# Graph transformer layer: edge aggregation, linear attention, top-2 expert feed-forward

A Trainium2 kernel in raw Bass, and a series of changes to it. Each change is traced through the code, then its result is given.

The kernel first sorts the edges into buckets by the tile that they add into, then gathers rows into `RING` and adds them into `X` through selection matmuls, six columns to a `hand`. Beside those hands, one phase projects queries, keys and values pair by pair and sums the key-value products, and a second phase applies the attention, the two norms and the mixing MLP to each pair. The last phase normalises all 25 tiles, routes on their mean, picks two experts and runs the feed-forward in blocks of 256 rows with operands split into high and low f32r parts. Each engine runs its own program, and named semaphores with explicit counts order every hand-over of SBUF buffers and of the eight PSUM banks. On the vector engine, `Chain` counts the increments of `dve_step` to order dependent instructions of that engine.

## The inputs

The reference program's inputs, by name, type and shape:

~~~text
x: float32 [3125, 256]
src: int32 [53125]
dst: int32 [53125]
edge_weight: float32 [53125]
L0_gnn_W: float32 [256, 256]
L0_gnn_b: float32 [256]
L0_mix_Wqkv: float32 [768, 256]
L0_mix_ln1_g: float32 [256]
L0_mix_ln1_b: float32 [256]
L0_mix_W1: float32 [256, 256]
L0_mix_b1: float32 [256]
L0_mix_W2: float32 [256, 256]
L0_mix_b2: float32 [256]
L0_mix_ln2_g: float32 [256]
L0_mix_ln2_b: float32 [256]
L0_ffn_Wr: float32 [256, 8]
L0_ffn_br: float32 [8]
L0_ffn_W1: float32 [8, 256, 512]
L0_ffn_b1: float32 [8, 512]
L0_ffn_W2: float32 [8, 512, 256]
L0_ffn_b2: float32 [8, 256]
L0_ffn_gamma: float32 [256]
L0_ffn_beta: float32 [256]
~~~

## The kernel

This version passes the check below. Parts that the changes do not touch are left out, as marked.

~~~python
import concourse.bass as bass
from concourse import mybir
from contextlib import ExitStack, contextmanager
def gps_layer_program(nc, x, row, col, weight, gnn_wT, gnn_b, qkv_wT, ln1_g, ln1_b, mix_w1T, mix_b1,
                      mix_w2T, mix_b2, ln2_g, ln2_b, router_w, router_b, exp_w1, exp_b1, exp_w2, exp_b2,
                      ffn_g, ffn_b, out, xg_dram):
    f32, bf16, i32, u32 = mybir.dt.float32, mybir.dt.bfloat16, mybir.dt.int32, mybir.dt.uint32
    f32r = mybir.dt.float32r
    ALU, ACT, AX = mybir.AluOpType, mybir.ActivationFunctionType, mybir.AxisListType
    P = 128
    N, C = out.shape
    TILES = x.shape[0] // P
    PAIRS = TILES // 2
    LAST = N - (TILES - 1) * P
    H, HD = 8, C // 8
    HH = H // 2
    CC = C // P
    EPS_ATTN, EPS_LN = 1e-6, 1e-5
    NE, FF = exp_w1.shape[0], exp_w1.shape[2]
    FJ = FF // P
    TOPK = 2
    CAPACITY = float(-(-N * 5 // (4 * NE)))
    EK = row.shape[1]
    GC = 13
    NG = EK // GC
    LC = 64
    assert NG * GC == EK and NG % 4 == 0 and TILES + GC + (TILES * (P - 1)) // P <= LC
    HAND = 6
    HANDS = 3
    RC = HANDS * HAND
    ROUNDS = 2 * PAIRS
    COLS = -(-(EK + TILES - 1) // HAND) * HAND
    TAIL = COLS // HAND - ROUNDS * HANDS
    assert TAIL == 2 and COLS <= 512
    VE = P + HH
    NH = TOPK * FJ
    BLK = 2 * P
    UPS = 4
    NBLK = N // BLK
    EARLY = PAIRS // 2
    assert NBLK == PAIRS and NBLK % 2 == 0 and NH == 8
    ctx = ExitStack()
    with ctx:
        def sb(name, shape, dt=f32):
            return scope.enter_context(nc.sbuf_tensor(name, shape, dt))
        def sem(name):
            return ctx.enter_context(nc.semaphore(name))
        scope = ctx
        X = sb("X", [P, TILES * C])
        XN = sb("XN", [P, TILES * C])
        XS = sb("XS", [P, 2, C])
        ST = sb("ST", [P, TILES * 6])
        MV = sb("MV", [P, TILES, 2])
        SD = sb("SD", [P, TILES])
        RS = sb("RS", [P, TILES])
        NM = sb("NM", [P, TILES])
        ROWC = sb("ROWC", [P, 5, C])
# ... lines 58 to 68 left out
        RW = sb("RW", [P, CC, NE])
        RB = sb("RB", [1, NE])
# ... lines 71 to 73 left out
        XT = sb("XT", [P, CC, 2, P])
        XGS = sb("XGS", [P, 2, 2, C])
        QKVW = sb("QKVW", [P, CC, 3 * C])
        GW = sb("GW", [P, CC, C])
# ... lines 78 to 81 left out
        GNB = sb("GNB", [P, C])
# ... lines 83 to 87 left out
        SW = sb("SW", [P, COLS])
        SPI = sb("SPI", [P, COLS], i32)
        SLI = sb("SLI", [P, COLS], i32)
        SLO = sb("SLO", [P, COLS])
        SIX = sb("SIX", [P, COLS], i32)
        BID = sb("BID", [1, ROUNDS + 1, -(-RC // 4) * 4], i32)
        VX = sb("VX", [P, 2, CC, VE])
        scope = ctx.enter_context(ExitStack())
        EROW = sb("EROW", [P, EK], i32)
        ECOL = sb("ECOL", [P, EK], i32)
        EW = sb("EW", [P, EK])
        EBI = sb("EBI", [P, EK], i32)
        EBF = sb("EBF", [P, EK], bf16)
        ELO = sb("ELO", [P, EK], i32)
        EPCI = sb("EPCI", [P, EK], i32)
        EPC = sb("EPC", [P, EK])
        SLOT = sb("SLOT", [P, EK])
        SLOTI = EBI
        TMPI = sb("TMPI", [P, EK], i32)
        LANE = sb("LANE", [P, EK])
        LCOL = sb("LCOL", [P, EK])
        JMAP = sb("JMAP", [P, NG])
        JPAIR = sb("JPAIR", [P, NG // 2])
        sort_scope = scope
        scope = ctx.enter_context(ExitStack())
        RESTART = sb("RESTART", [P, EK], bf16)
        OH = sb("OH", [P, TILES, EK], bf16)
        SC = sb("SC", [P, TILES, EK], bf16)
        NT = TILES * NG
        CNT = sb("CNT", [P, TILES, NG])
        Q1 = sb("Q1", [P, TILES, NG])
        Q0 = sb("Q0", [P, TILES, NG])
        RSB = sb("RSB", [P, TILES, NG])
        Q1I = sb("Q1I", [P, TILES, NG], i32)
        Q0I = sb("Q0I", [P, TILES, NG], i32)
        QLI = sb("QLI", [P, TILES, NG], i32)
        F0, F1 = Q0, Q1
        TCH = sb("TCH", [P, NG, TILES])
        LINC = sb("LINC", [P, NG, TILES])
        LOFF = sb("LOFF", [P, NG, TILES])
        RSG = sb("RSG", [P, NG, TILES])
        TAB0 = sb("TAB0", [P, NG, TILES], bf16)
        TAB1 = sb("TAB1", [P, NG, TILES], bf16)
        DC = sb("DC", [P, NG, TILES])
        DD = LINC
        NBI = sb("NBI", [P, TILES], i32)
        NBF = sb("NBF", [P, TILES])
        CBI = sb("CBI", [P, TILES])
        CB = sb("CB", [P, TILES])
        CBD = sb("CBD", [P, TILES])
        CBP = sb("CBP", [P, 1])
        CMP = sb("CMP", [P, COLS])
        PRD = sb("PRD", [P, 2, TILES, GC])
        scope.close()
        scope = sort_scope
        LH = sb("LH", [P, 4, GC, LC])
        AS = sb("AS", [P, 4, GC, P])
        OI = sb("OI", [P, 4, GC, P])
        LD = sb("LD", [P, GC, P])
        GSW = sb("GSW", [P, 2, P])
        GSP = sb("GSP", [P, 2, P])
        OJ = sb("OJ", [P, 2, COLS])
        scope.close()
        scope = until_ffn
        QT = sb("QT", [P, CC, TILES * P])
        RING = sb("RING", [P, RC, C])
        SEL = sb("SEL", [P, HAND, P])
        NK = sb("NK", [P, 2, C])
        EXK = sb("EXK", [P, 2, C])
        KS = sb("KS", [P, 2, C])
        NQ = sb("NQ", [P, CC, 2 * P])
        QR = sb("QR", [P, CC, 2 * P])
        KR = sb("KR", [P, 2, C])
        EQ = sb("EQ", [P, CC, 2 * P])
        KVM = sb("KVM", [P, CC, VE])
        QS = sb("QS", [P, 2, CC, P])
        DEN = sb("DEN", [P, 2, H])
        RZ = sb("RZ", [P, 2, H])
        TX = sb("TX", [P, 2, C])
        TN = sb("TN", [P, 2, C])
        NM2 = sb("NM2", [P, 2])
        ST2 = sb("ST2", [P, 2, 2, 6])
        MV2 = sb("MV2", [P, 2, 2, 2])
        SD2 = sb("SD2", [P, 2, 2])
        RS2 = sb("RS2", [P, 2, 2])
        HS = sb("HS", [P, CC, 2, P])
        apart = sb("apart", [P, 400])
        FB1A = sb("FB1A", [P, NE, FJ])
        FW1A = sb("FW1A", [P, NE, CC, FF])
        scope.close()
        scope = ctx
        QH = sb("QH", [P, CC, TILES * P], f32r)
        QL = sb("QL", [P, CC, TILES * P], f32r)
        NMS = sb("NMS", [P, 1])
        MEAN = sb("MEAN", [P, CC])
        R = sb("R", [1, 12, NE])
        RI = sb("RI", [1, NE], u32)
        WB = sb("WB", [P, TOPK])
        W1H = sb("W1H", [P, TOPK, CC, FF], f32r)
        W1L = sb("W1L", [P, TOPK, CC, FF], f32r)
        W2H = sb("W2H", [P, NH, C], f32r)
        W2L = sb("W2L", [P, NH, C], f32r)
        FB1 = sb("FB1", [P, TOPK, FJ])
        FB2 = sb("FB2", [P, TOPK, C])
        B2C = sb("B2C", [P, C])
        HF = sb("HF", [P, UPS, BLK])
        Y = sb("Y", [P, 2, C])
        YN = sb("YN", [P, 2, C])
        YO = sb("YO", [P, 2, C])
# ... lines 197 to 202 left out
        HFH = sb("HFH", [P, 2, NH, BLK], f32r)
        HFL = sb("HFL", [P, 2, NH, BLK], f32r)
        bank = [ctx.enter_context(nc.psum_tensor(f"bank{n}", [P, 512], f32)) for n in range(8)]
# ... lines 206 to 284 left out
        f_xn = sem("f_xn")
        f_tp = sem("f_tp")
        f_qh = sem("f_qh")
        f_ql = sem("f_ql")
        nm_summed = sem("nm_summed")
        mean_done = sem("mean_done")
        mean_col = sem("mean_col")
        logits_done = sem("logits_done")
        r_shift = sem("r_shift")
        r_exp = sem("r_exp")
        topi_ready = sem("topi_ready")
        topw_ready = sem("topw_ready")
        wb_done = sem("wb_done")
        up_in = sem("up_in")
        down_in = sem("down_in")
# ... lines 300 to 314 left out
        WEIGHTS_IN = 16 * 14
        block = ctx.enter_context(nc.Block())
        def tile(t):
            return bass.ds(t * C, C)
        def toks(t, n=P):
            return bass.ds(t * P, n)
        BATCHES = ((0, 6), (6, 14), (14, 22), (22, TILES))
        AHEAD = 8
        def turned_tile(t):
            return bank[t if t < 4 else 6 + t % 2][:, 0:C]
        def batch_of(t):
            return next(n for n, (lo, hi) in enumerate(BATCHES) if lo <= t < hi)
        def with_block(b):
            return [t for t in (AHEAD + 2 * b, AHEAD + 2 * b + 1) if t < TILES]
        iota_ps, ew_ps = bank[4][:, 0:P], bank[5][:, 0:EK]
        def first_of(i):
            return isinstance(i, int) and i == 0
        def per_chunk(m, i, s, n):
            return m[:, bass.ds((4 * i + s) * GC, GC)].rearrange("p (k o) -> p k o", o=1).to_broadcast([P, GC, n])
        def per_row(n):
            return iota_ps[:, 0:n].rearrange("p (o m) -> p o m", o=1).to_broadcast([P, GC, n])
        class Chain:
            def __init__(self, eng, s):
                self.eng, self.s, self.n, self.local = eng, s, 0, 0
            def mark(self, ins):
                ins.then_inc(self.s, 1)
                self.n = self.n + 1
                self.local += 1
            def settle(self):
                self.eng.wait_ge(self.s, self.n)
            def link(self, ins):
                self.mark(ins)
                self.settle()
            @contextmanager
            def loop(self, trips, per, first=0):
                base = self.n
                with self.eng.Fori(first, first + trips) as i:
                    self.n, self.local = i * per + (base - first * per), 0
                    yield i
                    assert self.local == per, (self.local, per)
                self.n = base + trips * per
        @block.sync
        def _(sp):
# ... lines 358 to 383 left out
            sp.wait_ge(slots_ready, 1)
            sp.dma_start(FB1A[:, :, :], exp_b1.rearrange("e p j -> p e j")).then_inc(up_in, 16)
            for e in range(NE):
                sp.wait_ge(chunk_mm[0], (e + 1) * RC)
# ... lines 388 to 390 left out
            for e, v in enumerate(chosen):
                sp.dma_start(FW2[:, e * FJ:(e + 1) * FJ, :], exp_w2[bass.ds(v, 1), :, :].rearrange("e (j p) d -> p (e j) d", p=P)).then_inc(down_in, 16)
            for e, v in enumerate(chosen):
                sp.dma_start(FB2[:, e, :], exp_b2[bass.ds(v, 1), :].to_broadcast([P, C])).then_inc(b2_in, 16)
# ... lines 395 to 490 left out
        def _(act):
# ... lines 492 to 525 left out
            def lanes(i, s):
# ... lines 527 to 531 left out
                chain.link(ins)
                act.activation(OI[:, s, :, :], LD[:, :, :], ACT.Relu, scale=-1.0, bias=ones[:, 0:1]).then_inc(oi_ready[s], 1)
            def evacuate(i, j):
                act.wait_ge(placed[j], i)
# ... lines 536 to 540 left out
                ins.then_inc(gs_ready[j], 1)
            def sort_step(i, before=True):
                lanes(i, 0)
                if before:
# ... lines 545 to 554 left out
            def loop_a(i, slots):
                for s in slots:
                    act.wait_ge(a_tp[s], i)
                    act.copy(XS[:, s, :], XN[:, tile(2 * i + s)]).then_inc(a_xs[s], 1)
                for s in slots:
                    act.wait_ge(a_tp[s], i + 1)
                    act.wait_ge(q_done, i)
                    act.copy(XT[:, :, s, :], bank[s][:, 0:C].rearrange("p (c n) -> p c n", n=P)).then_inc(a_xt[s], 1)
                for s in slots:
                    act.wait_ge(kv_done[s], i + 1)
                    act.wait_ge(ks_ready[s], i)
                    act.activation(NK[:, s, :], bank[2 + s][:, 0:C], ACT.Relu, scale=-1.0).then_inc(nk_ready[s], 1)
                    act.activation(KR[:, s, :], bank[2 + s][:, 0:C], ACT.Relu)
                    act.wait_ge(kvacc_done[s], i)
                    act.copy(VX[:, s, :, 0:P], bank[2 + s][:, C:2 * C].rearrange("p (c n) -> p c n", n=P)).then_inc(vx_ready[s], 1)
                    act.wait_ge(nk_ready[s], i + 1)
                    act.activation(EXK[:, s, :], NK[:, s, :], ACT.Exp, scale=-1.0).then_inc(ek_ready[s], 1)
                n = len(slots) * P
                q = bank[5][:, :].rearrange("p (c n) -> p c n", c=CC)[:, :, 0:n]
                act.wait_ge(q_done, i + 1)
                act.wait_ge(qt_ready, i)
                act.activation(NQ[:, :, 0:n], q, ACT.Relu, scale=-1.0).then_inc(nq_ready, 1)
                act.activation(QR[:, :, 0:n], q, ACT.Relu)
                act.wait_ge(nq_ready, i + 1)
                act.activation(EQ[:, :, 0:n], NQ[:, :, 0:n], ACT.Exp, scale=-1.0).then_inc(eq_ready, 1)
            with act.Fori(0, PAIRS) as i:
                loop_a(i, (0, 1))
            loop_a(PAIRS, (0,))
            def b_query(i, slots):
                for s in slots:
                    act.wait_ge(t_done[s], i)
                    act.wait_ge(qt_ready, PAIRS + 1)
                    act.copy(QS[:, s, :, :], QT[:, :, toks(2 * i + s)]).then_inc(qs_ready[s], 1)
            def b_std(i, slots, m, var, sd):
                act.wait_ge(var, i + 1)
                act.activation(SD2[:, m, 0:len(slots)], MV2[:, m, 0:len(slots), 1], ACT.Sqrt, bias=eps_ln[:, 0:1]).then_inc(sd, 1)
            def b_normalise(i, slots):
                act.wait_ge(nm1, i + 1)
                act.wait_ge(x1tp, i)
                for s in slots:
                    act.activation(XS[:, s, :], TX[:, s, :], ACT.Identity, bias=NM2[:, s:s + 1],
                                   scale=RS2[:, 0, s:s + 1]).then_inc(x1_ready[s], 1)
            def b_hidden(i, slots):
                n = len(slots) * P
                act.wait_ge(x1tp, i + 1)
                for s in range(2):
                    act.wait_ge(y_done[s], i)
                turned = bank[0][:, 0:len(slots) * C].rearrange("p (s c n) -> p s c n", n=P, c=CC)
                for c in range(CC):
                    act.activation(XT[:, c, 0:len(slots), :], turned[:, :, c, :], ACT.Identity,
                                   bias=L1B[:, c:c + 1], scale=L1G[:, c:c + 1]).then_inc(x1t, 1)
                act.wait_ge(h_done, i + 1)
                for c in range(CC):
                    ins = act.activation(HS[:, c, 0:len(slots), :],
                                         bank[5][:, c * 2 * P:c * 2 * P + n].rearrange("p (s n) -> p s n", n=P),
                                         ACT.Gelu, bias=B1C[:, c:c + 1])
                    ins.then_inc(hs_ready, 1)
# ... lines 612 to 614 left out
            b_normalise(0, (0, 1))
            b_hidden(0, (0, 1))
            b_query(2, (0, 1))
            b_std(1, (0, 1), 0, var1, sd1)
            b_normalise(1, (0, 1))
            b_hidden(1, (0, 1))
            with act.Fori(2, PAIRS - 1) as i:
                b_query(i + 1, (0, 1))
                b_std(i, (0, 1), 0, var1, sd1)
                b_std(i - 2, (0, 1), 1, var2, sd2)
                b_normalise(i, (0, 1))
                b_hidden(i, (0, 1))
            b_query(PAIRS, (0,))
# ... lines 628 to 635 left out
            b_hidden(PAIRS, (0,))
            def ffn_deviation(n):
                lo, hi = BATCHES[n]
                act.wait_ge(f_var, n + 1)
                act.activation(SD[:, lo:hi], MV[:, lo:hi, 1], ACT.Sqrt, bias=eps_ln[:, 0:1]).then_inc(f_sd, 1)
            def ffn_normalise(ts):
                for t in ts:
                    act.wait_ge(f_rstd, batch_of(t) + 1)
                    act.activation(XN[:, tile(t)], X[:, tile(t)], ACT.Identity, bias=NM[:, t:t + 1],
                                   scale=RS[:, t:t + 1]).then_inc(f_xn, 1)
            def ffn_high(ts):
                for t in ts:
                    act.wait_ge(f_tp, t + 1)
                    act.copy(QH[:, :, toks(t)], turned_tile(t).rearrange("p (c n) -> p c n", n=P)).then_inc(f_qh, 1)
            def router_exp(n, width):
                act.wait_ge(r_shift, n + 1)
                act.activation(R[0:1, 11, 0:width], R[0:1, 10, 0:width], ACT.Exp).then_inc(r_exp, 1)
            ffn_deviation(0)
            b_std(PAIRS, (0,), 1, var2, sd2)
            ffn_normalise(range(0, 6))
            ffn_deviation(1)
            ffn_high(range(0, 4))
            ffn_normalise(range(6, 8))
            ffn_deviation(2)
            ffn_normalise(range(8, 10))
            ffn_high(range(4, 6))
            ffn_deviation(3)
            act.activation(R[0:1, 1, 4:5], zeros[0:1, 0:1], ACT.Exp)
            ffn_high(range(6, 8))
            ffn_normalise(range(10, 12))
            router_exp(0, NE)
            router_exp(1, NE)
            router_exp(2, TOPK)
            act.activation(R[0:1, 1, 5:6], zeros[0:1, 0:1], ACT.Gelu)
            act.wait_ge(fb1_ready, 1)
            def hidden(b, ns, width=BLK):
                par = b % 2
                for n in ns:
                    s = n % UPS
                    act.wait_ge(up_done, b * NH + (n + 1))
                    if b or n >= UPS:
                        act.wait_ge(hl_ready, b * NH + (n + 1 - UPS))
                    if n == 0 and b >= 2:
                        act.wait_ge(down_done[0], b - 1)
                        act.wait_ge(down_done[1], b - 1)
                    for into in (HF[:, s, 0:width], HFH[:, par, n, 0:width]):
                        ins = act.activation(into, bank[s][:, 0:width], ACT.Gelu, bias=FB1[:, n // FJ, n % FJ:n % FJ + 1])
                    ins.then_inc(gelu_done, 1)
            for b in range(NBLK + 1):
                ffn_normalise(with_block(b))
                hidden(b, range(NH), BLK if b < NBLK else P)
                ffn_high(with_block(b))
        @block.vector
        def _(dve):
            chain = Chain(dve, dve_step)
            V = nc.vector
            def bcast(ap, shape):
                return ap.to_broadcast(shape)
            def settle_for_aggr():
                chain.settle()
# ... lines 696 to 707 left out
            UN = 5
# ... lines 709 to 751 left out
            HB = TILES // 2
# ... lines 753 to 862 left out
            def targets(r, cols=RC):
                _, base = nc.values_load_multi_w_load_instructions(
                    BID[0:1, bass.ds(r, 1), 0:cols].rearrange("p a c -> p (a c)"), engines=[mybir.EngineType.DVE],
                    min_val=0, max_val=(TILES - 1) * C,
                    skip_runtime_bounds_check_because="BID counts the buckets whose first column is at or before the "
                    "column, less one: the first bucket starts at column 0, so it lies in 0 .. TILES - 1, times C")
                return base
# ... lines 870 to 880 left out
            def hand(base, r, h, ks=range(HAND), final=False):
                for k in ks:
                    add(base, r, h, k)
                    if not final:
                        select(r, h + 1, k)
# ... lines 886 to 888 left out
            def a_feature(i, slots):
                for s in slots:
                    dve.wait_ge(ek_ready[s], i + 1)
                    dve.wait_ge(kvacc_done[s], i)
                    V.tensor_tensor(KS[:, s, :], KR[:, s, :], EXK[:, s, :], ALU.add).then_inc(ks_ready[s], 1)
                n = len(slots) * P
                dve.wait_ge(eq_ready, i + 1)
                V.tensor_tensor(QT[:, :, toks(2 * i, n)], QR[:, :, 0:n], EQ[:, :, 0:n], ALU.add).then_inc(qt_ready, 1)
            with dve.Fori(0, PAIRS) as i:
                base = targets(i)
                hand(base, i, 0)
                hand(base, i, 1)
                a_feature(i, (0, 1))
                hand(base, i, 2)
            base = targets(PAIRS)
# ... lines 904 to 921 left out
            def b_attend(i, slots):
                per_s = lambda f: [lambda s=s: f(s) for s in slots]
                for s in slots:
                    dve.wait_ge(t_done[s], i + 1)
                    dve.wait_ge(x1_ready[s], i)
                ps = lambda s: bank[1 + s][:, 0:CC * VE].rearrange("p (c n) -> p c n", n=VE)
                links([
                    per_s(lambda s: V.tensor_scalar(DEN[:, s, :].rearrange("p (c h) -> p c h", c=CC), ps(s)[:, :, P:VE], EPS_ATTN, None, ALU.add)),
                    per_s(lambda s: V.reciprocal(RZ[:, s, :], DEN[:, s, :])),
                    [lambda s=s, c=c: V.tensor_tensor(
                        TX[:, s, c * P:(c + 1) * P].rearrange("p (h d) -> p h d", d=HD),
                        ps(s)[:, c, 0:P].rearrange("p (h d) -> p h d", d=HD),
                        RZ[:, s, c * HH:(c + 1) * HH].rearrange("p (h o) -> p h o", o=1).to_broadcast([P, HH, HD]), ALU.mult)
                        for s in slots for c in range(CC)],
                    per_s(lambda s: V.tensor_tensor(TX[:, s, :], TX[:, s, :], XN[:, tile(2 * i + s)], ALU.add)),
                    per_s(lambda s: V.bn_stats(ST2[:, 0, s, :], TX[:, s, :])),
                ], carried=True)
                aggregate(0, slots, var1)
# ... lines 940 to 945 left out
            def b_out(i, slots):
                for s in slots:
                    dve.wait_ge(y_done[s], i + 1)
                links([[lambda s=s: V.bn_stats(ST2[:, 1, s, :], bank[3 + s][:, 0:C]) for s in slots]], carried=True)
                aggregate(1, slots, var2)
                dve.wait_ge(var2, i + 1)
                for s in slots:
                    V.scalar_tensor_tensor(out=TN[:, s, :], in0=bank[3 + s][:, 0:C], scalar=MV2[:, 1, s, 0:1],
                                           in1=L2G, op0=ALU.subtract, op1=ALU.mult).then_inc(y_used[s], 1)
            def b_update(i, slots, r, h, k):
                n = len(slots)
                dve.wait_ge(sd2, i + 1)
                chain.link(V.reciprocal(RS2[:, 1, 0:n], SD2[:, 1, 0:n]))
                for s in range(2):
                    dve.wait_ge(x_added[s], nth(r, h, k + 1 - s))
                for s in slots:
                    dve.wait_ge(y_used[s], i + 1)
                    xt = X[:, tile(2 * i + s)]
                    chain.mark(V.scalar_tensor_tensor(out=xt, in0=TN[:, s, :], scalar=RS2[:, 1, s:s + 1], in1=xt,
                                                      op0=ALU.mult, op1=ALU.add))
                chain.settle()
            b_attend_n, b_x1_n, b_out_n, b_update_n = 12, 1, 2, 3
            hand(base, PAIRS, 1)
            b_attend(0, (0, 1))
            hand(base, PAIRS, 2, range(0, 3))
            b_x1(0, (0, 1))
            hand(base, PAIRS, 2, range(3, 6))
            def b_step(i, before=None):
                r = i + PAIRS
                base = targets(r)
                hand(base, r, 0)
                b_attend(i, (0, 1))
                hand(base, r, 1, range(0, 3))
                b_x1(i, (0, 1))
                if before is not None:
                    b_update(before, (0, 1), r, 1, 3)
                hand(base, r, 1, range(3, 6))
                hand(base, r, 2)
                b_out(i - 1, (0, 1))
            b_step(1)
            with chain.loop(PAIRS - 2, b_attend_n + b_x1_n + b_out_n + b_update_n, first=2) as i:
                b_step(i, before=i - 2)
            base = targets(ROUNDS, TAIL * HAND)
            hand(base, ROUNDS, 0)
            b_update(PAIRS - 2, (0, 1), ROUNDS, 0, HAND)
            b_attend(PAIRS, (0,))
            b_out(PAIRS - 1, (0, 1))
            b_x1(PAIRS, (0,))
            hand(base, ROUNDS, 1, final=True)
            b_update(PAIRS - 1, (0, 1), ROUNDS, 1, HAND)
            def batch_statistics(lo, hi):
                for t in range(lo, hi):
                    tile_statistics(t, f_stats)
            def batch_variance(n):
                lo, hi = BATCHES[n]
                dve.wait_ge(f_stats, hi)
                mean_and_variance(lo, hi).then_inc(f_var, 1)
            def batch_rstd(n):
                lo, hi = BATCHES[n]
                dve.wait_ge(f_sd, n + 1)
                chain.link(V.reciprocal(RS[:, lo:hi], SD[:, lo:hi]))
                V.scalar_tensor_tensor(out=NM[:, lo:hi], in0=MV[:, lo:hi, 0], scalar=-1.0, in1=RS[:, lo:hi],
                                       op0=ALU.mult, op1=ALU.mult).then_inc(f_rstd, 1)
            def low_parts(ts):
                for t in ts:
                    dve.wait_ge(f_qh, t + 1)
                    V.tensor_tensor(QL[:, :, toks(t)], turned_tile(t).rearrange("p (c n) -> p c n", n=P),
                                    QH[:, :, toks(t)].bitcast(f32), ALU.subtract).then_inc(f_ql, 1)
            batch_statistics(0, 6)
            batch_variance(0)
# ... lines 1016 to 1022 left out
            batch_rstd(1)
            batch_statistics(18, 22)
            batch_variance(2)
            batch_statistics(22, TILES)
            batch_rstd(2)
            batch_variance(3)
            low_parts(range(0, 1))
            batch_rstd(3)
            dve.wait_ge(f_rstd, len(BATCHES))
            V.tensor_reduce(NMS[:, :], NM[:, 0:TILES - 1], AX.X, ALU.add).then_inc(nm_summed, 1)
            low_parts(range(1, 6))
            dve.wait_ge(mean_done, 1)
            V.tensor_scalar(MEAN[:, :], bank[4][:, 0:CC], 1.0 / N, None, ALU.mult).then_inc(mean_col, 1)
            dve.wait_ge(logits_done, 1)
            chain.link(V.tensor_tensor(R[0:1, 0, :], bank[5][0:1, 0:NE], RB[:, :], ALU.add))
            chain.link(V.tensor_reduce(R[0:1, 1, 0:1], R[0:1, 0, :], AX.X, ALU.max))
            V.tensor_scalar(R[0:1, 10, :], R[0:1, 0, :], R[0:1, 1, 0:1], None, ALU.subtract).then_inc(r_shift, 1)
            def over_sum(dst, width, n):
                dve.wait_ge(r_exp, n)
                chain.link(V.tensor_reduce(R[0:1, 1, 1:2], R[0:1, 11, 0:width], AX.X, ALU.add))
                chain.link(V.reciprocal(R[0:1, 1, 2:3], R[0:1, 1, 1:2]))
                return V.tensor_scalar(dst, R[0:1, 11, 0:width], R[0:1, 1, 2:3], None, ALU.mult)
            chain.link(over_sum(R[0:1, 2, :], NE, 1))
            chain.link(V.tensor_scalar(R[0:1, 3, :], R[0:1, 2, :], float(N), 1.0, ALU.mult, ALU.max))
            chain.link(V.reciprocal(R[0:1, 4, :], R[0:1, 3, :]))
# ... lines 1048 to 1052 left out
            dve.wait_ge(topi_ready, 1)
            dve.wait_ge(up_in, 16 * (NE + 1))
            _, chosen = nc.values_load_multi_w_load_instructions(
                RI[0:1, 0:TOPK], engines=[mybir.EngineType.DVE], min_val=0, max_val=NE - 1,
# ... lines 1057 to 1059 left out
            def low_w1(e):
                return V.tensor_tensor(flat1(W1L, e), w1(e), flat1(W1H, e).bitcast(f32), ALU.subtract)
            chain.mark(V.tensor_copy(flat1(W1H, 0), w1(0)))
            chain.link(over_sum(R[0:1, 7, :], NE, 2))
            V.tensor_scalar(R[0:1, 10, 0:TOPK], R[0:1, 7, 0:TOPK], R[0:1, 7, 0:1], None, ALU.subtract).then_inc(r_shift, 1)
            low_w1(0).then_inc(w1_split, 1)
            for e in range(TOPK):
                ins = V.tensor_copy(FB1[:, e, :], FB1A[:, bass.ds(chosen[e], 1), :].rearrange("p e j -> p (e j)"))
            ins.then_inc(fb1_ready, 1)
            over_sum(R[0:1, 9, 0:TOPK], TOPK, 3).then_inc(topw_ready, 1)
            chain.link(V.tensor_copy(flat1(W1H, 1), w1(1)))
            low_w1(1).then_inc(w1_split, 1)
            def scale_w2():
                dve.wait_ge(wb_done, 1)
                chain.link(V.tensor_copy(WB[:, :], bank[5][:, 0:TOPK]))
                dve.wait_ge(down_in, 16 * TOPK)
                for e in range(TOPK):
                    chain.mark(V.tensor_scalar(FW2[:, e * FJ:(e + 1) * FJ, :], FW2[:, e * FJ:(e + 1) * FJ, :], WB[:, e:e + 1], None, ALU.mult))
                chain.settle()
                chain.link(V.tensor_copy(W2H[:, :, :], FW2[:, :, :]))
                V.tensor_tensor(W2L[:, :, :], FW2[:, :, :], W2H[:, :, :].bitcast(f32), ALU.subtract).then_inc(w2_scaled, 1)
            def mix_b2():
                dve.wait_ge(b2_in, 16 * TOPK)
                chain.link(V.tensor_scalar(B2C[:, :], FB2[:, 0, :], WB[:, 0:1], None, ALU.mult))
                V.scalar_tensor_tensor(out=B2C[:, :], in0=FB2[:, 1, :], scalar=WB[:, 1:2], in1=B2C[:, :],
                                       op0=ALU.mult, op1=ALU.add).then_inc(b2_ready, 1)
            def split_hidden(b, par, ns, width=BLK):
                for n in ns:
                    s = n % UPS
                    dve.wait_ge(gelu_done, b * NH + (n + 1))
                    V.tensor_tensor(HFL[:, par, n, 0:width], HF[:, s, 0:width], HFH[:, par, n, 0:width].bitcast(f32),
                                    ALU.subtract).then_inc(hl_ready, 1)
            def out_statistics(b, s):
                dve.wait_ge(down_done[s], b + 1)
                dve.wait_ge(res_ready, 4 * b + 2 * (s + 1))
                V.tensor_tensor(Y[:, s, :], bank[4 + s][:, 0:C], XN[:, tile(2 * b + s)], ALU.add).then_inc(y_read[s], 1)
                dve.wait_ge(y_read[s], b + 1)
                chain.mark(V.bn_stats(ST3[:, s, :], Y[:, s, :]))
                settle_for_aggr()
                chain.link(V.bn_aggr(MV3[:, s, :], ST3[:, s, :]))
                V.tensor_scalar(VE3[:, s:s + 1], MV3[:, s, 1:2], EPS_LN, None, ALU.add).then_inc(v3_ready, 1)
            def out_norm(b, s):
                chain.mark(V.scalar_tensor_tensor(out=YN[:, s, :], in0=Y[:, s, :], scalar=MV3[:, s, 0:1], in1=FG,
                                                  op0=ALU.subtract, op1=ALU.mult))
                dve.wait_ge(rs3_ready, 2 * b + (s + 1))
                dve.wait_ge(out_done[s], b * 16)
                chain.settle()
                V.scalar_tensor_tensor(out=YO[:, s, :], in0=YN[:, s, :], scalar=RS3[:, s:s + 1], in1=X[:, tile(2 * b + s)],
                                       op0=ALU.mult, op1=ALU.add).then_inc(yo_ready[s], 1)
            def out_step(b, width=BLK):
                nxt = (b + 1) % 2
                split_hidden(b + 1, nxt, range(0, 4), width)
                out_norm(b - 1, 1)
                out_statistics(b, 0)
                low_parts(with_block(b + 1))
                split_hidden(b + 1, nxt, range(4, 8), width)
                out_norm(b, 0)
                out_statistics(b, 1)
            split_hidden(0, 0, range(0, 4))
            low_parts(range(6, AHEAD))
            split_hidden(0, 0, range(4, 8))
            scale_w2()
            low_parts(with_block(0))
            split_hidden(1, 1, range(0, 4))
            mix_b2()
            split_hidden(1, 1, range(4, 8))
            low_parts(with_block(1))
            out_statistics(0, 0)
            out_norm(0, 0)
            out_statistics(0, 1)
            for b in range(1, NBLK):
                out_step(b, BLK if b + 1 < NBLK else P)
            out_norm(NBLK - 1, 1)
            out_statistics(NBLK, 0)
            out_norm(NBLK, 0)
        @block.tensor
        def _(pe):
            T = nc.tensor
            pe.wait_ge(gw_in, 16)
            pe.wait_ge(pool_const, 1)
            def transpose_tile(into, src):
                for c in range(CC):
                    ins = T.transpose(into[:, c * P:(c + 1) * P], src[:, c * P:(c + 1) * P], ident[:, :])
                return ins
# ... lines 1144 to 1156 left out
            BEFORE = PAIRS // 3
# ... lines 1158 to 1161 left out
            HB = TILES // 2
            pe.wait_ge(counted, TILES)
            last_k = SC[:, :, :].rearrange("p b (g k) -> p b g k", k=GC)[:, :, :, GC - 1]
            T.matmul(bank[4][:, 0:HB * NG], onesb[:, :], last_k[:, 0:HB, :], start=True, stop=True)
            T.matmul(bank[5][:, 0:(TILES - HB) * NG], onesb[:, :], last_k[:, HB:TILES, :], start=True, stop=True).then_inc(totals_done, 1)
            with pe.Fori(BEFORE, PAIRS - 1) as i:
                xg_tiles(i, (0, 1), (0, 1))
            xg_tiles(PAIRS - 1, (0, 1), (0,))
            xg_tiles(PAIRS, (0,), ())
            pe.wait_ge(bid_cmp, 1)
            T.matmul(bank[6][0:1, 0:COLS], ones[0:TILES, 0:1], CMP[0:TILES, :], start=True, stop=True).then_inc(bid_sum, 1)
            pe.wait_ge(tables_ready, 1)
            def rank(g, s):
                G = 2 * g + s
# ... lines 1176 to 1181 left out
                T.matmul(ps, row0[:, :], tab(TAB0), start=False, stop=False)
                T.matmul(ps, row0[:, :], tab(TAB1), start=False, stop=True).then_inc(rank_done[s], 1)
            with pe.Fori(0, NG // 2) as g:
                rank(g, 0)
# ... lines 1186 to 1197 left out
            def place(i, j):
                pe.wait_ge(gs_ready[j], i + 1)
                pe.wait_ge(oj_ready[j], i + 1)
                T.matmul(bank[6][:, 0:COLS], GSW[:, j, :], OJ[:, j, :], start=False, stop=False, skip_group_check=True)
                T.matmul(bank[7][:, 0:COLS], GSP[:, j, :], OJ[:, j, :], start=False, stop=False, skip_group_check=True).then_inc(placed[j], 1)
            def sort_step(i, before=True):
                group(i, 0)
                group(i, 1)
# ... lines 1206 to 1214 left out
            T.matmul(bank[6][:, 0:COLS], zeros[:, :], iota_c[:, :], start=False, stop=True)
            T.matmul(bank[7][:, 0:COLS], zeros[:, :], iota_c[:, :], start=False, stop=True).then_inc(table_done, 1)
            def hand(r, h, ks=range(HAND)):
                for k in ks:
                    s = k % 2
                    n = r * (RC // 2) + (h * (HAND // 2) + k // 2)
                    pe.wait_ge(sel_ready[s], n + 1)
                    pe.wait_ge(x_added[s], n)
                    if k == ks[0]:
                        pe.wait_ge(gathered[h], r * (16 * HAND) + 16 * HAND)
                    T.matmul(bank[6 + s][:, 0:C], SEL[:, k, :], RING[:, h * HAND + k, :], start=True, stop=True).then_inc(chunk_mm[s], 1)
            pe.wait_ge(w_in, WEIGHTS_IN)
            pe.wait_ge(slots_ready, 1)
# ... lines 1228 to 1266 left out
            a_outer(PAIRS, (0,), LAST)
            T.matmul(bank[4][:, 0:CC * VE], zeros[:, :], iota_c[:, 0:CC * VE], start=False, stop=True).then_inc(kv_summed, 1)
            hand(PAIRS, 1, range(2, 6))
            pe.wait_ge(kvm_ready, CC)
            def b_attend(i, slots):
                for s in slots:
                    pe.wait_ge(qs_ready[s], i + 1)
                    pe.wait_ge(var1, i)
                    for c in range(CC):
                        ins = T.matmul(bank[1 + s][:, c * VE:(c + 1) * VE], QS[:, s, c, :], KVM[:, c, :], start=True, stop=True)
                    ins.then_inc(t_done[s], 1)
# ... lines 1278 to 1283 left out
            def b_hidden(i, slots):
                n = len(slots) * P
                pe.wait_ge(x1t, i * CC + CC)
                pe.wait_ge(hs_ready, i * CC)
                for h in range(CC):
                    for c in range(CC):
                        ins = T.matmul(bank[5][:, h * 2 * P:h * 2 * P + n], W1[:, c, h * P:(h + 1) * P],
                                       XT[:, c, 0:len(slots), :], start=(c == 0), stop=(c == CC - 1))
                ins.then_inc(h_done, 1)
            def b_project(i, slots):
                pe.wait_ge(hs_ready, i * CC + CC)
                for s in slots:
# ... lines 1296 to 1298 left out
                    for c in range(CC):
                        T.matmul(bank[3 + s][:, c * P:(c + 1) * P], XT[:, c, s, :], ident[:, :], start=False, stop=False, skip_group_check=True)
                    T.matmul(bank[3 + s][:, 0:C], ones[0:1, :], B2R[0:1, :], start=False, stop=True).then_inc(y_done[s], 1)
            b_attend(0, (0, 1))
            hand(PAIRS, 2)
# ... lines 1304 to 1306 left out
            def b_step(i, following):
                r = i + PAIRS
                hand(r, 0)
                b_project(i - 1, (0, 1))
                hand(r, 1, range(0, 5))
                b_attend(i + 1, following)
                hand(r, 1, range(5, 6))
                b_transpose(i, (0, 1))
                hand(r, 2)
                b_hidden(i, (0, 1))
            with pe.Fori(1, PAIRS - 1) as i:
                b_step(i, (0, 1))
            b_step(PAIRS - 1, (0,))
# ... lines 1320 to 1323 left out
            hand(ROUNDS, 1, range(2, 6))
            b_hidden(PAIRS, (0,))
            b_project(PAIRS, (0,))
            def ffn_transpose(ts):
                for t in ts:
                    pe.wait_ge(f_xn, t + 1)
                    if t >= 6:
                        pe.wait_ge(f_ql, t - 1)
                    transpose_tile(turned_tile(t), XN[:, tile(t)]).then_inc(f_tp, 1)
            def scaled_sum(n):
                lo, hi = BATCHES[n]
                pe.wait_ge(f_rstd, n + 1)
                for t in range(lo, hi):
                    rows = P if t < TILES - 1 else LAST
                    for c in range(CC):
                        T.matmul(bank[4][:, c:c + 1], X[0:rows, bass.ds(t * C + c * P, P)], RS[0:rows, t:t + 1],
                                 start=False, stop=False, skip_group_check=True)
            T.matmul(bank[4][:, 0:CC], zeros[:, :], iota_c[:, 0:CC], start=True, stop=False)
            scaled_sum(0)
            ffn_transpose(range(0, 4))
            scaled_sum(1)
            ffn_transpose(range(4, 6))
            scaled_sum(2)
            scaled_sum(3)
            T.matmul(bank[4][:, 0:CC], ones[0:LAST, :], NM[0:LAST, TILES - 1:TILES].to_broadcast([LAST, CC]), start=False, stop=False, skip_group_check=True)
            pe.wait_ge(nm_summed, 1)
            T.matmul(bank[4][:, 0:CC], ones[:, :], NMS[:, 0:1].to_broadcast([P, CC]), start=False, stop=True).then_inc(mean_done, 1)
            ffn_transpose(range(6, 8))
            pe.wait_ge(mean_col, 1)
            for c in range(CC):
                ins = T.matmul(bank[5][0:1, 0:NE], MEAN[:, c:c + 1], RW[:, c, :], start=(c == 0), stop=(c == CC - 1))
            ins.then_inc(logits_done, 1)
            def products(into, pairs):
                terms = [term for lh, ll, rh, rl in pairs for term in ((ll, rh), (lh, rl), (lh, rh))]
                for m, (left, right) in enumerate(terms):
                    ins = T.matmul(into, left, right, start=(m == 0), stop=(m == len(terms) - 1))
                return ins
            def up(b, n, width):
                s = n % UPS
                e, j = divmod(n, FJ)
                f, at = slice(j * P, (j + 1) * P), bass.ds(b * BLK, width)
                if n == 0:
                    pe.wait_ge(f_ql, min(2 * b + 2, TILES) if b else 4)
                if b or n >= UPS:
                    pe.wait_ge(gelu_done, b * NH + (n + 1 - UPS))
# ... lines 1369 to 1377 left out
            def ups(b, ns):
                for n in ns:
                    up(b, n, BLK if b < NBLK else P)
            pe.wait_ge(w1_split, 1)
            ups(0, range(0, FJ))
            pe.wait_ge(topw_ready, 1)
            T.matmul(bank[5][:, 0:TOPK], ones[0:1, :], R[0:1, 9, 0:TOPK], start=True, stop=True).then_inc(wb_done, 1)
            pe.wait_ge(w1_split, TOPK)
            ups(0, range(FJ, NH))
            ffn_transpose(with_block(0))
            ups(1, range(NH))
            ffn_transpose(with_block(1))
            pe.wait_ge(w2_scaled, 1)
            down(0, 0, 0)
            down(0, 0, 1)
            for b in range(1, NBLK):
                for u in range(2):
                    ups(b + 1, range(u * NH // 2, (u + 1) * NH // 2))
                    down(b, b % 2, u)
                ffn_transpose(with_block(b + 1))
            down(NBLK, 0, 0)
def kernel(**inputs):
    import numpy as _np
    import concourse.bacc as _bacc
    from concourse import mybir as _mybir
# ... lines 1403 to 1431 left out
    for name, a in laid.items():
        a = _np.ascontiguousarray(a)
        arrays[f"in_{name}"] = a
        args.append(nc.dram_tensor(f"in_{name}", a.shape, _mybir.dt.from_np(a.dtype), kind="ExternalInput").ap())
    f32 = _mybir.dt.float32
    args.append(nc.dram_tensor("out_0", (n, c), f32, kind="ExternalOutput").ap())
    args.append(nc.dram_tensor("xg_rows", (tiles * 128, c), f32, kind="Internal").ap())
# ... lines 1439 to 1442 left out
~~~

## The check

Each version is built for the chip and then run in the instruction-level simulator with its race detector on. The run must end, and the outputs must be finite and agree with the reference within bounds. A version can fail by a data race (a PSUM bank conflict among them), a semaphore race, a deadlock, NaN or inf, wrong values, a read of memory that it has not written, or a refusal by the build. The simulator fills memory that was never written with NaN and refuses most reads of bytes that still belong to an earlier tile.

## Change 1, to the kernel above

~~~diff
--- before.py
+++ after.py
@@ -964,7 +964,6 @@
                     chain.mark(V.scalar_tensor_tensor(out=xt, in0=TN[:, s, :], scalar=RS2[:, 1, s:s + 1], in1=xt,
                                                       op0=ALU.mult, op1=ALU.add))
                 chain.settle()
-            b_attend_n, b_x1_n, b_out_n, b_update_n = 12, 1, 2, 3
             hand(base, PAIRS, 1)
             b_attend(0, (0, 1))
             hand(base, PAIRS, 2, range(0, 3))
@@ -983,7 +982,7 @@
                 hand(base, r, 2)
                 b_out(i - 1, (0, 1))
             b_step(1)
-            with chain.loop(PAIRS - 2, b_attend_n + b_x1_n + b_out_n + b_update_n, first=2) as i:
+            for i in range(2, PAIRS):
                 b_step(i, before=i - 2)
             base = targets(ROUNDS, TAIL * HAND)
             hand(base, ROUNDS, 0)
~~~

The change replaces the vector engine's `chain.loop` over `b_step` with a Python `for` over the same pairs and deletes the four per-pass link counts. Two things are to be checked: whether `chain.n` equals the number of `dve_step` increments issued at every `settle` in and after the unrolled steps, and whether the registers loaded by each `targets(r)` call stay valid and within the engine's supply.

`Chain.mark` attaches one increment and adds one to `self.n`. Per step, `b_attend` hands `links` 2 + 2 + 4 + 2 + 2 = 12 instructions, `b_out` hands it 2, `b_update` has one `link` and two `mark`s, and the deleted line gives `b_x1` one: 18. `chain.loop` set `self.n` to `i * per + (base - first * per)`, so pass i began at base + 18(i - 2) and the exit value was base + 180 for ten passes. Unrolled, i runs from 2 to 11 and the marks carry `self.n` through the same values, so every `settle` awaits exactly what was issued. At i = 2 `before` is 0, and `if before is not None` still calls `b_update`.

`targets(r)` loads `RC` = 18 values from row r of `BID`; r is 14 to 23 and `BID` has 25 rows. Their last use is `hand(base, r, 2)` in the same step, and `base` is local to `b_step`. One set of 18 is live at a time, just as in `b_step(1)`, which already stood outside any loop. Each step loads before it uses, so no value is stale and the demand does not grow.

Verdict: it passes the check.

Result: the version passed the check.

## Change 2, to the kernel above

~~~diff
--- before.py
+++ after.py
@@ -577,7 +577,7 @@
                 act.activation(QR[:, :, 0:n], q, ACT.Relu)
                 act.wait_ge(nq_ready, i + 1)
                 act.activation(EQ[:, :, 0:n], NQ[:, :, 0:n], ACT.Exp, scale=-1.0).then_inc(eq_ready, 1)
-            with act.Fori(0, PAIRS) as i:
+            for i in range(PAIRS):
                 loop_a(i, (0, 1))
             loop_a(PAIRS, (0,))
             def b_query(i, slots):
@@ -618,7 +618,7 @@
             b_std(1, (0, 1), 0, var1, sd1)
             b_normalise(1, (0, 1))
             b_hidden(1, (0, 1))
-            with act.Fori(2, PAIRS - 1) as i:
+            for i in range(2, PAIRS - 1):
                 b_query(i + 1, (0, 1))
                 b_std(i, (0, 1), 0, var1, sd1)
                 b_std(i - 2, (0, 1), 1, var2, sd2)
~~~

The change turns two scalar-engine `act.Fori` loops, around `loop_a` and around the middle steps of the second phase, into unrolled Python loops. Two things are to be checked: whether each wait and slice in `loop_a` takes with a Python integer the value it took with the register, and whether the semaphore counts in `b_query`, `b_std`, `b_normalise` and `b_hidden` still match their producers.

`loop_a` contains no test on `i`; it uses `i` only in waits and in `tile(2 * i + s)`. With integers 0 to 11 the waits such as `act.wait_ge(a_tp[s], i)` take 0 to 11, those on `i + 1` take 1 to 12, and the slices cover tiles 0 to 23. Zero passes at once, as a register holding zero did. Each pass raises `nk_ready[s]`, `ek_ready[s]`, `nq_ready` and `eq_ready` once, so after pass i they stand at i + 1, the value that `loop_a` and `a_feature` await. `loop_a(PAIRS, (0,))` already passed an integer.

The second loop runs i = 2 to 10. `b_query(i + 1, ...)` covers pairs 3 to 11, between the printed `b_query(2, (0, 1))` and `b_query(PAIRS, (0,))`; its `t_done[s]` count matches one increment per `b_attend` on the tensor engine. `b_std` awaits `var1` at 3 to 11 and `var2` at 1 to 9. `b_normalise` raises `x1_ready[s]` once, and `b_hidden` raises `x1t` and `hs_ready` `CC` times, against waits on `i * CC + CC`. The instructions and their order are unchanged, so every count agrees.

Verdict: it passes the check.

Result: the version passed the check.

## Change 3, to the kernel above

~~~diff
--- before.py
+++ after.py
@@ -171,8 +171,8 @@
         SD2 = sb("SD2", [P, 2, 2])
         RS2 = sb("RS2", [P, 2, 2])
         HS = sb("HS", [P, CC, 2, P])
+        FB1A = sb("FB1A", [P, NE, FJ])
         apart = sb("apart", [P, 400])
-        FB1A = sb("FB1A", [P, NE, FJ])
         FW1A = sb("FW1A", [P, NE, CC, FF])
         scope.close()
         scope = ctx
@@ -319,9 +319,12 @@
         def toks(t, n=P):
             return bass.ds(t * P, n)
         BATCHES = ((0, 6), (6, 14), (14, 22), (22, TILES))
-        AHEAD = 8
+        FT_SLOTS = [bank[n][:, 0:C] for n in range(4)] + [bank[n][:, C:2 * C] for n in range(4)] + \
+                   [bank[n][:, m * C:(m + 1) * C] for n in (6, 7) for m in range(2)]
+        AHEAD = len(FT_SLOTS)
+        FT_RING = 4
         def turned_tile(t):
-            return bank[t if t < 4 else 6 + t % 2][:, 0:C]
+            return FT_SLOTS[t] if t < AHEAD else FT_SLOTS[AHEAD - FT_RING + (t - AHEAD) % FT_RING]
         def batch_of(t):
             return next(n for n, (lo, hi) in enumerate(BATCHES) if lo <= t < hi)
         def with_block(b):
@@ -664,9 +667,11 @@
             ffn_high(range(6, 8))
             ffn_normalise(range(10, 12))
             router_exp(0, NE)
+            ffn_high(range(8, 10))
             router_exp(1, NE)
             router_exp(2, TOPK)
             act.activation(R[0:1, 1, 5:6], zeros[0:1, 0:1], ACT.Gelu)
+            ffn_high(range(10, AHEAD))
             act.wait_ge(fb1_ready, 1)
             def hidden(b, ns, width=BLK):
                 par = b % 2
@@ -1026,11 +1031,11 @@
             batch_statistics(22, TILES)
             batch_rstd(2)
             batch_variance(3)
-            low_parts(range(0, 1))
+            low_parts(range(0, 2))
             batch_rstd(3)
             dve.wait_ge(f_rstd, len(BATCHES))
             V.tensor_reduce(NMS[:, :], NM[:, 0:TILES - 1], AX.X, ALU.add).then_inc(nm_summed, 1)
-            low_parts(range(1, 6))
+            low_parts(range(2, 4))
             dve.wait_ge(mean_done, 1)
             V.tensor_scalar(MEAN[:, :], bank[4][:, 0:CC], 1.0 / N, None, ALU.mult).then_inc(mean_col, 1)
             dve.wait_ge(logits_done, 1)
@@ -1071,7 +1076,7 @@
             low_w1(1).then_inc(w1_split, 1)
             def scale_w2():
                 dve.wait_ge(wb_done, 1)
-                chain.link(V.tensor_copy(WB[:, :], bank[5][:, 0:TOPK]))
+                chain.link(V.tensor_copy(WB[:, :], bank[4][:, C:C + TOPK]))
                 dve.wait_ge(down_in, 16 * TOPK)
                 for e in range(TOPK):
                     chain.mark(V.tensor_scalar(FW2[:, e * FJ:(e + 1) * FJ, :], FW2[:, e * FJ:(e + 1) * FJ, :], WB[:, e:e + 1], None, ALU.mult))
@@ -1115,10 +1120,12 @@
                 split_hidden(b + 1, nxt, range(4, 8), width)
                 out_norm(b, 0)
                 out_statistics(b, 1)
+            low_parts(range(4, 6))
             split_hidden(0, 0, range(0, 4))
-            low_parts(range(6, AHEAD))
+            low_parts(range(6, 8))
             split_hidden(0, 0, range(4, 8))
             scale_w2()
+            low_parts(range(8, AHEAD))
             low_parts(with_block(0))
             split_hidden(1, 1, range(0, 4))
             mix_b2()
@@ -1327,8 +1334,8 @@
             def ffn_transpose(ts):
                 for t in ts:
                     pe.wait_ge(f_xn, t + 1)
-                    if t >= 6:
-                        pe.wait_ge(f_ql, t - 1)
+                    if t >= AHEAD:
+                        pe.wait_ge(f_ql, t - FT_RING + 1)
                     transpose_tile(turned_tile(t), XN[:, tile(t)]).then_inc(f_tp, 1)
             def scaled_sum(n):
                 lo, hi = BATCHES[n]
@@ -1353,6 +1360,7 @@
             for c in range(CC):
                 ins = T.matmul(bank[5][0:1, 0:NE], MEAN[:, c:c + 1], RW[:, c, :], start=(c == 0), stop=(c == CC - 1))
             ins.then_inc(logits_done, 1)
+            ffn_transpose(range(8, AHEAD))
             def products(into, pairs):
                 terms = [term for lh, ll, rh, rl in pairs for term in ((ll, rh), (lh, rl), (lh, rh))]
                 for m, (left, right) in enumerate(terms):
@@ -1381,7 +1389,7 @@
             pe.wait_ge(w1_split, 1)
             ups(0, range(0, FJ))
             pe.wait_ge(topw_ready, 1)
-            T.matmul(bank[5][:, 0:TOPK], ones[0:1, :], R[0:1, 9, 0:TOPK], start=True, stop=True).then_inc(wb_done, 1)
+            T.matmul(bank[4][:, C:C + TOPK], ones[0:1, :], R[0:1, 9, 0:TOPK], start=True, stop=True).then_inc(wb_done, 1)
             pe.wait_ge(w1_split, TOPK)
             ups(0, range(FJ, NH))
             ffn_transpose(with_block(0))
~~~

The change moves `FB1A` below `apart`, gives turned tiles twelve PSUM half-bank slots, reorders the copies around them, and moves the `WB` product to bank 4. Two things are to be checked: whether `FB1A` shares no bytes with anything written before its last read, and whether every `FT_SLOTS` entry is read by `ffn_high` and `low_parts` before its columns are overwritten.

`apart` holds 400 fp32, so the swap starts `FB1A` 1,600 bytes lower and leaves `FW1A` in place. `FB1A` is last read by the vector engine's copy into `FB1`, which follows `dve.wait_ge(logits_done, 1)`. The tensor engine raises `logits_done` only after it has transposed tiles 0 to 5, and the order breaks among those tiles.

`FT_SLOTS` has twelve entries, so `AHEAD` is 12. By columns the slots hold: tile 12 awaits `f_ql` at 9, which covers tile 8 in the same half bank. By bank they do not. Tile 0 sits in `bank[0][:, 0:C]` and tile 4 in `bank[0][:, C:2 * C]`. For tile 4 `if t >= AHEAD` is false, so only `f_xn` at 5 is awaited. The scalar engine reaches that count inside `ffn_normalise(range(0, 6))`, ahead of `ffn_high(range(0, 4))`. `scaled_sum(1)` needs `ffn_deviation(1)`, also ahead of it.

Nothing therefore orders tile 4's transpose after the scalar engine's copy of tile 0. The Trainium skill's PSUM page says that two engines on one bank and quadrant collide even at disjoint columns.

Verdict: it fails with a data race.

Result: the version failed with a data race.

~~~text
PsumBankConflict: PSUM bank conflict (core 0): PE WRITE(bank0) and the earlier Activation READ(bank0) both use PSUM bank 0, partitions 0-31, and nothing orders them: the earlier instruction is Activation instruction #690 and engine PE is only synchronized with Activation instructions through #689. Two engines may not access one 2048-byte PSUM bank within the same 32-partition quadrant at the same time, reads included and whether or not their bytes overlap (here partitions 0-127 on Activation and 0-127 on PE): the bank is one single-ported RAM per partition and the hardware does not arbitrate. On trn2 the NEFF runs to completion and NRT reports TRAINIUM_NC_ERROR_TYPE_PSUM_COLLISION (NRT_EXEC_COMPLETED_WITH_ERR, code 1004), a colliding read can return corrupted data and a colliding Activation or DVE write is mostly dropped; measured for every pairing of a PE write, an Activation read or write and a DVE read or write in one block, clean across quadrants and across banks. Order the two with a semaphore wait, or put them on different banks. (neuron-cc's scheduler fences such pairs, in a pass concourse does not run; Tile serializes the accesses to each PSUM bank.)
[cut]
~~~

## Change 4, to the kernel above

~~~diff
--- before.py
+++ after.py
@@ -667,6 +667,7 @@
             router_exp(1, NE)
             router_exp(2, TOPK)
             act.activation(R[0:1, 1, 5:6], zeros[0:1, 0:1], ACT.Gelu)
+            ffn_high(range(10, AHEAD))
             act.wait_ge(fb1_ready, 1)
             def hidden(b, ns, width=BLK):
                 par = b % 2
@@ -1026,7 +1027,7 @@
             batch_statistics(22, TILES)
             batch_rstd(2)
             batch_variance(3)
-            low_parts(range(0, 1))
+            low_parts(range(0, 2))
             batch_rstd(3)
             dve.wait_ge(f_rstd, len(BATCHES))
             V.tensor_reduce(NMS[:, :], NM[:, 0:TILES - 1], AX.X, ALU.add).then_inc(nm_summed, 1)
~~~

The change adds `ffn_high(range(10, AHEAD))` before the scalar engine's `fb1_ready` wait and widens the vector engine's first `low_parts` call to `range(0, 2)`. Two things are to be checked: whether each `f_ql` count awaited by `ffn_transpose` and `up` still implies that the tiles concerned have been read from PSUM, and whether `f_qh` counts tiles in the order in which `low_parts` waits for them.

`low_parts` raises `f_ql` once per tile handled. The first call now handles tiles 0 and 1, and `low_parts(range(1, 6))` handles 1 to 5, so tile 1 is counted twice: `f_ql` stands at 5 after tile 3 and at 6 after tile 4. `turned_tile` puts tiles 4 and 6 both in `bank[6]`, and tile 6's guard `pe.wait_ge(f_ql, t - 1)` asks for 5. That count no longer covers tile 4's subtraction, which reads `bank[6]`. The preceding `nm_summed` wait does not help, because the vector engine raises it before `low_parts(range(1, 6))`. `up`'s first wait, for 4, follows tile 7's wait for 6, which does cover the tiles in banks 0 to 3.

`AHEAD` is 8, so the added `range(10, AHEAD)` is empty and `f_qh` still counts tiles in order; tile 1's second pass awaits 2 again, which holds.

The tensor engine can thus write tile 6 into `bank[6]` while the vector engine reads tile 4 from it on the same partitions. The Trainium skill's PSUM page calls that a collision: the hardware does not arbitrate, and the read returns wrong data.

Verdict: it fails with a data race.

Result: the version failed with a data race.

~~~text
PsumBankConflict: PSUM bank conflict (core 0): PE WRITE(bank6) and the earlier DVE READ(bank6) both use PSUM bank 6, partitions 0-31, and nothing orders them: the earlier instruction is DVE instruction #1632 and engine PE is only synchronized with DVE instructions through #1631. Two engines may not access one 2048-byte PSUM bank within the same 32-partition quadrant at the same time, reads included and whether or not their bytes overlap (here partitions 0-127 on DVE and 0-127 on PE): the bank is one single-ported RAM per partition and the hardware does not arbitrate. On trn2 the NEFF runs to completion and NRT reports TRAINIUM_NC_ERROR_TYPE_PSUM_COLLISION (NRT_EXEC_COMPLETED_WITH_ERR, code 1004), a colliding read can return corrupted data and a colliding Activation or DVE write is mostly dropped; measured for every pairing of a PE write, an Activation read or write and a DVE read or write in one block, clean across quadrants and across banks. Order the two with a semaphore wait, or put them on different banks. (neuron-cc's scheduler fences such pairs, in a pass concourse does not run; Tile serializes the accesses to each PSUM bank.)
[cut]
~~~

## Change 5, to the kernel above

~~~diff
--- before.py
+++ after.py
@@ -682,7 +682,7 @@
                         ins = act.activation(into, bank[s][:, 0:width], ACT.Gelu, bias=FB1[:, n // FJ, n % FJ:n % FJ + 1])
                     ins.then_inc(gelu_done, 1)
             for b in range(NBLK + 1):
-                ffn_normalise(with_block(b))
+                ffn_normalise([t for t in with_block(b) if t >= 10])
                 hidden(b, range(NH), BLK if b < NBLK else P)
                 ffn_high(with_block(b))
         @block.vector
@@ -894,7 +894,7 @@
                 n = len(slots) * P
                 dve.wait_ge(eq_ready, i + 1)
                 V.tensor_tensor(QT[:, :, toks(2 * i, n)], QR[:, :, 0:n], EQ[:, :, 0:n], ALU.add).then_inc(qt_ready, 1)
-            with dve.Fori(0, PAIRS) as i:
+            for i in range(PAIRS):
                 base = targets(i)
                 hand(base, i, 0)
                 hand(base, i, 1)
~~~

The change limits the per-block `ffn_normalise` calls to tiles from 10 upward and unrolls the vector engine's first `dve.Fori` over `hand` and `a_feature`. Two things are to be checked: whether `XN` is final for every tile when `ffn_transpose` reads it, given the `f_xn` counts it awaits, and whether each unrolled `targets(i)` supplies valid registers within the engine's supply.

Before its block loop the scalar engine normalises tiles 0 to 11 in order, so `f_xn` at t + 1 covers each of them. Tiles 8 and 9 are now normalised only there, and `ffn_transpose(with_block(0))` awaits 9 and 10. Tiles 10 and 11 are normalised again at b = 1 and later tiles first at their own b, each raising `f_xn` to t + 3, while the transpose awaits t + 1. `gelu_done` closes that gap: `ffn_transpose(with_block(b))` follows `up` for all eight n of block b, and n = 7 awaits `b * NH + 4`. That count needs `hidden(b, ...)` up to n = 3, which stands behind `ffn_normalise` of those tiles on the scalar engine's queue; the Trainium skill's PSUM page calls that queue strictly FIFO. `XN` holds the normalised tile at each of these reads.

`targets(i)` loads `RC` = 18 values from `BID` row i, 0 to 11 of 25 rows. Their last use is `hand(base, i, 2)` in the same pass, after which `base` is rebound. One set of 18 is live at a time, the same demand as the straight-line `targets(PAIRS)` that follows.

Verdict: it passes the check.

Result: the version passed the check.
